# A change to a kernel

A Trainium2 kernel in raw Bass. Each change is traced through the code before it is run; then its result is given, and at the end why.

## The inputs

From the reference program:

~~~python
kernel_name = 'mk_recurrent_d1_jaxref_r8_2f2a8e'
~~~

The reference program's inputs, by name, type and shape:

~~~text
L0_attn_hidden_states: float32 [4, 256, 512]
L0_attn_W_in: float32 [2048, 512]
L0_attn_conv_w: float32 [1024, 4]
L0_attn_conv_b: float32 [1024]
L0_attn_Wx: float32 [64, 1024]
L0_attn_dt_ln_w: float32 [32]
L0_attn_b_ln_w: float32 [16]
L0_attn_c_ln_w: float32 [16]
L0_attn_Wdt: float32 [1024, 32]
L0_attn_dt_bias: float32 [1024]
L0_attn_A: float32 [1024, 16]
L0_attn_D_param: float32 [1024]
L0_attn_W_out: float32 [512, 1024]
L0_ffn_gate_w: float32 [8, 512]
L0_ffn_gate_b: float32 [8]
L0_ffn_expert_w: float32 [8, 512, 512]
L0_ffn_expert_b: float32 [8, 512]
~~~

## The kernel

This version passes the check below. Parts that the changes do not touch are left out, as marked.

~~~python
import concourse.bass as bass
from concourse import mybir
from contextlib import ExitStack
F32 = mybir.dt.float32
U32 = mybir.dt.uint32
ALU = mybir.AluOpType
ACT = mybir.ActivationFunctionType
AX = mybir.AxisListType
P = 128
BATCHES, STEPS, HID = 4, 256, 512
CHAN, STATES, TAPS, RANK = 1024, 16, 4, 32
SSM = RANK + 2 * STATES
EXPERTS = 8
TOKENS = BATCHES * STEPS
TT = TOKENS // P
TB = STEPS // P
KT = HID // P
JT = CHAN // P
UNITS = BATCHES * JT
NC = 4
CH = STATES // NC
CW = NC * STEPS
CHUNKS = UNITS * CH
GJ = 4
GW = TB * CHAN // GJ
ETILES = TT + EXPERTS - 1
SLOTS = ETILES * P
LN_EPS, RMS_EPS = 1e-5, 1e-6
PAIRS = UNITS // 2
BP = JT // 2
R_STATE, R_U, R_DELTA, R_YD = 6, 12, 4, 16
POOLED = CH - 1
PRODUCT_AHEAD = POOLED
C_ID, C_TRI, C_ONE = 0, P, 2 * P
C_GRP = 3 * P
C_IOTA = C_GRP + SSM
C_IOTA8 = C_IOTA + EXPERTS
C_STEP = C_IOTA8 + EXPERTS
C_TILE = C_STEP + EXPERTS
C_MASK = C_TILE + ETILES
C_ALL = C_MASK + EXPERTS * TT
V_TAP, V_CB, V_DTB, V_D, V_A = 0, TAPS, TAPS + 1, TAPS + 2, TAPS + 3
V_ALL = V_A + STATES
SUM = 2
U_AT = ((), (2, 4, 9, 20), (0, 3, 6, 19), (3, 15, 17, 18))
G_AT = ((3, 4), (6, 8, 11, 19), (1, 4, 10, 18), (4, 6, 13, 17))
X_AT = (0, 23, 22, 22)
SILU_AT = (6, 23, 21, 21)
E_AT = (13, 15, 18, 21, 25, 27, 30, 31, 34, 39, 42, 45, 48, 52, 56)
O_AT = ((60, 65, 74, 75), (84, 87, 90, 101), (107, 113, 119, 121))
GATHER_AT, SILU_ROWS_AT = (58, 79, 100), (62, 85, 105)
LAST_O_AT = (116, 125)
AFTER = dict(TA=1, UA=2, UC=2, GA=1, XA=1, EV=1, BA=1, OM=2,
             XS=1, XM=1, XR=2, XP=2, XN=3)
BEFORE = dict(D=7, DX=6, DE=5, DP=5, DW=4, DM=3)
XT_BEFORE, Y_AFTER, B_AFTER = 2, 1, 2
ROUTE_AT = (3, 3, 4, 4)
SCATTER_AT, SCATTER_EVERY = 5, 1
FIRST = ("XM", "XS", "UA", "FG", "OL", "E", "DP", "T", "XN", "G", "UC", "OM", "XR", "XP", "D", "XT", "X",
         "CH", "B", "LG", "U", "BL", "RT", "RO", "TA", "DE", "DW", "RP", "OF", "GA", "SC", "OA", "O", "DX", "SU",
         "OP", "LN", "XA", "Y", "BA", "BE", "DM", "EV", "OQ")
LAST = CHUNKS + SUM + Y_AFTER + 2
def timetable():
    at = {q: [] for q in range(-1, LAST + 1)}
    def put(q, *task):
        at[q].append(task)
    at[-1] = [("LN", 0), ("LN", 1), ("T", 0), ("T", 1), ("TA", 0), ("TA", 1), ("LN", 2), ("LN", 3), ("LN", 4),
              ("U", 0), ("UA", 0), ("UC", 0), ("U", 1), ("UA", 1), ("UC", 1), ("SU", 0), ("LN", 5),
              ("U", 2), ("UA", 2), ("UC", 2), ("SU", 1), ("U", 3), ("UA", 3), ("UC", 3), ("SU", 2), ("SU", 3),
              ("G", 0, 0), ("GA", 0, 0), ("LN", 6), ("LN", 7), ("X", 0), ("XS", 0), ("XM", 0), ("XR", 0),
              ("T", 2), ("XP", 0), ("TA", 2), ("XN", 0),
              ("D", 0), ("DX", 0), ("DE", 0), ("DP", 0), ("DW", 0), ("T", 3), ("LG", 0), ("LG", 1), ("DM", 0)]
    at[0] = [("TA", 3), ("G", 0, 1), ("T", 4), ("TA", 4), ("GA", 0, 1), ("T", 5), ("TA", 5),
             ("LG", 2), ("T", 6), ("TA", 6), ("T", 7), ("TA", 7), ("LG", 3), ("LG", 4)]
    at[1] = [("LG", 5)]
    at[2] = [("LG", 6), ("LG", 7)]
    for i in range(UNITS):
        put(CH * (i + 1) + SUM - 1 + Y_AFTER, "Y", i)
    for p in range(PAIRS):
        base = 2 * CH * p
        if p:
            for stage, steps in BEFORE.items():
                put(base - steps, stage, p)
        if p < PAIRS - 1:
            put(base + 2 * CH + SUM + B_AFTER, "B", p)
            put(base + 2 * CH + SUM + B_AFTER + AFTER["BA"], "BA", p)
    for b in range(BATCHES):
        base = max(b - 1, 0) * CH * JT
        for n, r in enumerate(U_AT[b]):
            p = BP * b + n
            put(base + r, "U", p)
            put(base + r + AFTER["UA"], "UA", p)
            put(base + r + AFTER["UC"], "UC", p)
        for n, r in enumerate(G_AT[b]):
            g = GJ - len(G_AT[b]) + n
            put(base + r, "G", b, g)
            put(base + r + AFTER["GA"], "GA", b, g)
        if b:
            for n in range(BP):
                put(base + SILU_AT[b], "SU", BP * b + n)
            put(base + X_AT[b], "X", b)
            for stage in ("XS", "XM", "XR", "XP", "XN"):
                put(base + X_AT[b] + AFTER[stage], stage, b)
        put(base + SILU_AT[b], "SG", b)
    for q, stage in zip(ROUTE_AT, ("CH", "RT", "RO", "RP")):
        put(q, stage)
    for n in range(TT):
        put(SCATTER_AT + n * SCATTER_EVERY // 2, "SC", n)
    for k, q in enumerate(E_AT):
        put(q - XT_BEFORE, "XT", k)
        put(q - XT_BEFORE + AFTER["XA"], "XA", k)
        put(q, "E", k)
        put(q + AFTER["EV"], "EV", k)
    for b, steps in enumerate(O_AT):
        put(GATHER_AT[b], "FG", b)
        if b == 2:
            put(GATHER_AT[b], "FG", 3)
        put(SILU_ROWS_AT[b], "SF", b)
        for n, q in enumerate(steps):
            put(q, "O", b, n // 2, n % 2)
            put(q + AFTER["OM"], "OM", b, n // 2, n % 2)
            if n % 2:
                put(q + AFTER["OM"], "OA", b, n // 2)
    end = CHUNKS + SUM + Y_AFTER
    for h, q in enumerate((end - CH, end)):
        put(q, "BL", h)
        put(q + 1, "BE", h)
    put(end - 2, "OQ")
    put(end + 1, "OL")
    put(end + 2, "OF")
    for tt in range(TB):
        put(LAST_O_AT[tt], "OP", tt)
    for q in range(1, LAST + 1):
        at[q].sort(key=lambda t: FIRST.index("SU" if t[0] in ("SG", "SF") else t[0]))
    return at
TIMES = timetable()
PLAN = [(q, TIMES[q]) for q in range(-1, LAST + 1)]
ORDER = [t for _, ts in PLAN for t in ts]
PE_KINDS = ("T", "U", "X", "XM", "D", "G", "RT", "XT", "E", "B", "O", "OP")
JOBS = [t for t in ORDER if t[0] in PE_KINDS]
BANK, BEFORE_IN_BANK, _had = {}, {}, [None, None]
for _t in JOBS:
    _b = 1 - BANK[("OP", 0)] if ("OP", 0) in BANK else len(BANK) % 2
    BANK[_t], BEFORE_IN_BANK[_t], _had[_b] = _b, _had[_b], _t
def on_vector(chunks):
    return chunks - on_gpsimd(chunks)
def on_gpsimd(chunks):
    return (chunks + CH - 1 - POOLED) // CH
def ordinal(task):
    return [t for t in ORDER if t[0] == task[0]].index(task)
def ssm_moe_program(nc, x, w_u, w_g, chan, w_x, w_dt, norm_w, gate_b, gate_w, exp_w, exp_b, w_out, consts, out):
    xs = nc.dram_tensor("tokens_by_expert", (SLOTS, HID), F32, kind="Internal").ap()
    ys = nc.dram_tensor("expert_rows", (SLOTS, HID), F32, kind="Internal").ap()
    bc = nc.dram_tensor("bc_by_state", (BATCHES, 2 * STATES * STEPS), F32, kind="Internal").ap()
    ctx = ExitStack()
    with ctx:
        def sb(name, shape, dt=F32):
            return ctx.enter_context(nc.sbuf_tensor(name, shape, dt))
        def pb(name, shape):
            return ctx.enter_context(nc.psum_tensor(name, shape, F32))
        def sem(name):
            return ctx.enter_context(nc.semaphore(name))
# ... lines 163 to 182 left out
        st = sb("st", [P, R_STATE, CW])
# ... lines 184 to 200 left out
        NE = EXPERTS * TT
# ... lines 202 to 215 left out
        ysum = yp[:, 0:TB * P].rearrange("p (t c) -> p t c", t=TB)
        l_x = [sem(f"l_x{t}") for t in range(TT)]
        l_wu = [sem(f"l_wu{j}") for j in range(JT)]
        l_cst, l_ch, l_rw, l_lnw, l_wx, l_wdt, l_gw, l_wg, l_wo = (sem(n) for n in (
            "l_cst", "l_ch", "l_rw", "l_lnw", "l_wx", "l_wdt", "l_gw", "l_wg", "l_wo"))
        l_b = [sem(f"l_b{c}") for c in range(CH)]
        l_c = [sem(f"l_c{c}") for c in range(CH)]
        l_xg = [sem(f"l_xg{s}") for s in range(2)]
        l_e = [sem(f"l_e{s}") for s in range(2)]
        l_xr = [sem(f"l_xr{t}") for t in range(TB)]
        l_fg = [sem(f"l_fg{t}") for t in range(TT)]
        s_zero, s_bc, s_scat = sem("s_zero"), sem("s_bc"), sem("s_scat")
        s_ys = sem("s_ys")
        s_out = [sem(f"s_out{t}") for t in range(TB)]
        exp_done, wb_done, pb_done, scan_done, cm_done, nsum_done = (sem(n) for n in (
            "exp_done", "wb_done", "pb_done", "scan_done", "cm_done", "nsum_done"))
        filled = {n: sem(f"filled_{n}") for n in PE_KINDS + ("LG", "BL", "OQ", "OL")}
        freed = {n: sem(f"freed_{n}") for n in PE_KINDS[:-1] + ("LG", "BL")}
        cleared, zeroed, const_half = sem("cleared"), sem("zeroed"), sem("const_half")
        var_done, rstd_done, xn_done = sem("var_done"), sem("rstd_done"), sem("xn_done")
        ua_done, tap_done = sem("ua_done"), sem("tap_done")
        silu_u, silu_g, silu_f, ud_done = sem("silu_u"), sem("silu_g"), sem("silu_f"), sem("ud_done")
        sq_done, ms_done = sem("sq_done"), sem("ms_done")
        rms_log, rms_done = sem("rms_log"), sem("rms_done")
        spx_done, spe_done, spl_done = sem("spx_done"), sem("spe_done"), sem("spl_done")
        delta_done, w_done, wp_done = sem("delta_done"), sem("w_done"), sem("wp_done")
        y_taken = sem("y_taken")
        oneh_done, routed = sem("oneh_done"), sem("routed")
        out_done, tail_mul, tail_done, chain = sem("out_done"), sem("tail_mul"), sem("tail_done"), sem("chain")
        block = ctx.enter_context(nc.Block())
        def state(q):
            return st[:, q % R_STATE, :].rearrange("p (n t) -> p n t", n=NC)
        def bank(task):
            return mp[BANK[task]]
        def pair(ring, p, size):
            at = 2 * p % size
            return ring[:, at:at + 2, :].rearrange("p u t -> p (u t)")
        last_pair = wp[:, 0:STEPS], dA[0][:, 0:STEPS]
        def rows_of(b, tt):
            return fg[:, tt, :] if b < 2 else gt[:, 0, b - 2, tt * HID:(tt + 1) * HID]
        @block.sync
        def _(sp):
            def x_tile(t):
                return x[t * P:(t + 1) * P, :]
            for t in range(2):
                sp.dma_start(xn[:, t, :], x_tile(t)).then_inc(l_x[t], 16)
            for j in range(JT):
                sp.dma_start(wu[:, j, :, :], w_u[:, j, :, :]).then_inc(l_wu[j], 16)
                if j in (1, 3, 4):
                    t = {1: 2, 3: 3, 4: 4}[j]
                    sp.dma_start(xn[:, t, :], x_tile(t)).then_inc(l_x[t], 16)
            for t in range(5, TT):
                sp.dma_start(xn[:, t, :], x_tile(t)).then_inc(l_x[t], 16)
            sp.dma_start(wg[:, :, :], w_g).then_inc(l_wg, 16)
            def store_bc(b):
                sp.wait_ge(freed["XM"], b + 1)
                sp.dma_start(bc[b].rearrange("(s t) -> s t", t=STEPS), nt[RANK:SSM, :]).then_inc(s_bc, 16)
            def load_bc(b, c, which):
                sp.wait_ge(s_bc, 16 * (b + 1))
                last = CH * JT * b - CH + c
                if which == 0:
                    if b and c == POOLED:
                        sp.wait_ge(pb_done, on_gpsimd(last + 1))
                    elif b:
                        sp.wait_ge(wb_done, on_vector(last + 1))
                    src = bc[b, c * CW:(c + 1) * CW]
                    sp.dma_start(bb[:, c * CW:(c + 1) * CW], src.partition_broadcast(P)).then_inc(l_b[c], 16)
                else:
                    if b:
                        sp.wait_ge(cm_done, last + 1)
                    src = bc[b, (CH + c) * CW:(CH + c + 1) * CW]
                    sp.dma_start(cb[:, c * CW:(c + 1) * CW], src.partition_broadcast(P)).then_inc(l_c[c], 16)
            def load_expert_tokens(k):
                if k == 0:
                    sp.wait_ge(s_scat, 16 * TT)
                if k >= 2:
                    sp.wait_ge(filled["XT"], k - 1)
                sp.dma_start(xg[:, k % 2, :], xs[k * P:(k + 1) * P, :]).then_inc(l_xg[k % 2], 16)
            def load_expert_weights(k):
                s = k % 2
                if k == 0:
                    sp.wait_ge(s_scat, 16 * TT)
                    sp.wait_ge(freed["T"], TT)
                if k >= 2:
                    sp.wait_ge(filled["E"], k - 1)
                    sp.wait_ge(freed["E"], k - 1)
                e = sp.value_load(ek[0:1, k:k + 1], min_val=0, max_val=EXPERTS - 1)
                sp.dma_start(ew[:, s, :, :], exp_w[bass.ds(e, 1), :, :, :].rearrange("o p k h -> (o p) k h")).then_inc(l_e[s], 16)
                sp.dma_start(ebr[:, s, :], exp_b[bass.ds(e, 1), :].broadcast_to([P, HID])).then_inc(l_e[s], 16)
            def store_expert_tile(k):
                sp.wait_ge(freed["E"], k + 1)
                sp.dma_start(ys[k * P:(k + 1) * P, :], yr[:, :]).then_inc(s_ys, 16)
            def load_residual(b, tt):
                if b:
                    sp.wait_ge(s_out[tt], 16 * b)
                else:
                    sp.wait_ge(s_zero, 16)
                sp.dma_start(xr[:, tt, :], x_tile(TB * b + tt)).then_inc(l_xr[tt], 16)
            store_bc(0)
            for c in range(CH):
                load_bc(0, c, 0)
            for c in range(CH):
                load_bc(0, c, 1)
            for q, tasks in PLAN[1:]:
                b, r = divmod(q, CH * JT)
                if b + 1 < BATCHES and r >= 28:
                    load_bc(b + 1, r - 28, 0)
                if 1 <= b < BATCHES and r < CH:
                    load_bc(b, r, 1)
                for t in tasks:
                    if t[0] == "XN":
                        store_bc(t[1])
                    if t == ("SC", 0):
                        load_residual(0, 0)
                        load_residual(0, 1)
                    if t == ("SC", TT - 1):
                        sp.wait_ge(routed, 1)
                        for k in range(2):
                            load_expert_tokens(k)
                            load_expert_weights(k)
                    if t[0] == "XA" and t[1] + 2 < ETILES:
                        load_expert_tokens(t[1] + 2)
                    if t[0] == "EV":
                        store_expert_tile(t[1])
                        if t[1] + 2 < ETILES:
                            load_expert_weights(t[1] + 2)
                        if t[1] == ETILES - 1:
                            sp.wait_ge(filled["E"], ETILES)
                            sp.dma_start(wo, w_out).then_inc(l_wo, 16)
                    if t[0] == "OA":
                        _, ob, tt = t
                        sp.wait_ge(out_done, TB * ob + tt + 1)
                        row = (TB * ob + tt) * P
                        sp.dma_start(out[row:row + P, :], xr[:, tt, :]).then_inc(s_out[tt], 16)
                    if t[0] == "O" and t[1] and t[2:] == (0, 0):
                        load_residual(t[1], 0)
                        load_residual(t[1], 1)
                    if t == ("OP", 1):
                        load_residual(BATCHES - 1, 0)
                        load_residual(BATCHES - 1, 1)
            for tt, done in ((1, tail_done), (0, out_done)):
                sp.wait_ge(done, 1 if tt else TB * (BATCHES - 1) + 1)
                row = (TB * (BATCHES - 1) + tt) * P
                sp.dma_start(out[row:row + P, :], xr[:, tt, :]).then_inc(s_out[tt], 16)
            for tt in range(TB):
                sp.wait_ge(s_out[tt], 16 * BATCHES)
        @block.gpsimd
        def _(pool):
            pool.memset(half[:, :], -0.5).then_inc(const_half, 1)
            pool.wait_ge(const_half, 1)
            def product(q):
                i, c = divmod(q, CH)
                pool.wait_ge(l_b[c], 16 * (i // JT + 1))
                pool.wait_ge(w_done, i // 2 + 1)
                if q >= R_STATE:
                    pool.wait_ge(nsum_done, q - R_STATE + 1)
                nc.gpsimd.tensor_tensor(state(q), wsb[:, (i % 2) * STEPS:(i % 2 + 1) * STEPS].unsqueeze(1).broadcast_to([P, NC, STEPS]),
                                        bb[:, c * CW:(c + 1) * CW].rearrange("p (n t) -> p n t", n=NC),
                                        ALU.mult).then_inc(pb_done, 1)
            for q, tasks in PLAN:
                if 0 <= q < CHUNKS:
                    i, c = divmod(q, CH)
                    pool.wait_ge(l_c[c], 16 * (i // JT + 1))
                    pool.wait_ge(scan_done, q + 1)
                    nc.gpsimd.tensor_tensor(st[:, q % R_STATE, :], st[:, q % R_STATE, :], cb[:, c * CW:(c + 1) * CW],
                                            ALU.mult).then_inc(cm_done, 1)
                    if (q + PRODUCT_AHEAD) % CH == POOLED and q + PRODUCT_AHEAD < CHUNKS:
                        product(q + PRODUCT_AHEAD)
                for t in tasks:
                    if t[0] == "LN":
                        pool.wait_ge(var_done, t[1] + 1)
                        nc.gpsimd.tensor_tensor(rstd[:, t[1]:t[1] + 1], mv[:, t[1], 1:2], half[:, 0:1],
                                                ALU.pow).then_inc(rstd_done, 1)
                    if t == ("LN", 5):
                        pool.wait_ge(zeroed, 1)
                        pool.dma_start(xs.rearrange("(k p) h -> p k h", p=P),
                                       xr[:, 0:1, :].broadcast_to([P, ETILES, HID])).then_inc(s_zero, 16)
                    if t[0] == "DP":
                        p = t[1]
                        pool.wait_ge(spl_done, p + 1)
                        pool.wait_ge(freed["D"], p + 1)
                        d = pair(dl, p, R_DELTA)
                        nc.gpsimd.tensor_tensor(d, d, spx[:, :], ALU.add).then_inc(delta_done, 1)
                    if t[0] == "DW":
                        p = t[1]
                        pool.wait_ge(delta_done, p + 1)
                        pool.wait_ge(silu_u, p + 1)
                        if p:
                            pool.wait_ge(wp_done, p)
                            pool.wait_ge(pb_done, 2 * p)
                        nc.gpsimd.tensor_tensor(wsb[:, :], pair(dl, p, R_DELTA), pair(ur, p, R_U), ALU.mult).then_inc(w_done, 1)
                    if t[0] == "SC":
                        if t[1] == 0:
                            pool.wait_ge(routed, 1)
                            pool.wait_ge(s_zero, 16)
                            pool.wait_ge(xn_done, TT)
                        pool.indirect_dma_start(xs, bass.IndirectOffsetOnAxis(ap=slot[:, t[1]:t[1] + 1], axis=0),
                                                xn[:, t[1], :], None).then_inc(s_scat, 16)
                    if t[0] == "FG":
                        b = t[1]
                        if b == 0:
                            pool.wait_ge(s_ys, 16 * ETILES)
                        if b == 1:
                            pool.wait_ge(out_done, TB * b)
                        if b == 2:
                            pool.wait_ge(y_taken, JT * (b + 1))
                        for tt in range(TB):
                            tile = TB * b + tt
                            pool.indirect_dma_start(rows_of(b, tt), None, ys,
                                                    bass.IndirectOffsetOnAxis(ap=slot[:, tile:tile + 1], axis=0)
                                                    ).then_inc(l_fg[tile], 16)
                    if t[0] == "OA":
                        _, b, tt = t
                        pool.wait_ge(freed["O"], 2 * (TB * b + tt + 1))
                        pool.wait_ge(l_xr[tt], 16 * (b + 1))
                        nc.gpsimd.tensor_tensor(xr[:, tt, :], xr[:, tt, :], rows_of(b, tt), ALU.add).then_inc(out_done, 1)
                    if t[0] == "OF":
                        pool.wait_ge(tail_mul, 1)
                        pool.wait_ge(l_xr[0], 16 * BATCHES)
                        nc.gpsimd.tensor_tensor(xr[:, 0, :], xr[:, 0, :], rows_of(BATCHES - 1, 0), ALU.add).then_inc(out_done, 1)
        @block.scalar
        def _(act):
            act.dma_start(cst[:, :], consts).then_inc(l_cst, 16)
            act.dma_start(ch[:, :, :], chan).then_inc(l_ch, 16)
            act.dma_start(wx[:, :, :], w_x).then_inc(l_wx, 16)
            act.dma_start(lnw[:, :], norm_w).then_inc(l_lnw, 16)
            act.dma_start(wdt[:, :], w_dt).then_inc(l_wdt, 16)
            act.dma_start(gw[:, :, :], gate_w).then_inc(l_gw, 16)
            act.dma_start(rw[:, :], gate_b.broadcast_to([P, EXPERTS])).then_inc(l_rw, 16)
            nc.scalar.preload_act_table_set("silu_and_others")
            act.wait_ge(l_ch, 16)
            def exps(q):
                i, c = divmod(q, CH)
                j = i % JT
                if q == 0:
                    act.wait_ge(cleared, 1)
                if c == 0:
                    act.wait_ge(delta_done, i // 2 + 1)
                if q >= 2:
                    act.wait_ge(scan_done, q - 1)
                for n in range(NC):
                    at = V_A + NC * c + n
                    last = nc.scalar.activation(dA[q % 2][:, n * STEPS + 1:(n + 1) * STEPS], dl[:, i % R_DELTA, 1:STEPS],
                                                ACT.Exp, scale=ch[:, j, at:at + 1])
                last.then_inc(exp_done, 1)
            def skip(i):
                act.wait_ge(silu_u, i // 2 + 1)
                if i >= 2:
                    act.wait_ge(nsum_done, CH * (i - 2) + 1)
                j = i % JT
                nc.scalar.activation(ud[:, i % 2, :], ur[:, i % R_U, :], ACT.Copy,
                                     scale=ch[:, j, V_D:V_D + 1]).then_inc(ud_done, 1)
            def table(name):
                nc.scalar.preload_act_table_set(name)
            silus = ("SU", "SG", "SF")
            for q, tasks in PLAN:
                if 0 <= q < CHUNKS:
                    if q == 0:
                        exps(0)
                        skip(0)
                    if q + 1 < CHUNKS:
                        exps(q + 1)
                        if (q + 1) % CH == 0:
                            skip((q + 1) // CH)
                for at, t in enumerate(tasks):
                    n = ordinal(t)
                    if q >= 0 and t[0] in silus and (not at or tasks[at - 1][0] not in silus):
                        table("silu_and_others")
                    job = {"TA": "T", "UA": "U", "XS": "X", "GA": "G", "XA": "XT", "BA": "B", "DX": "D"}.get(t[0])
                    if job:
                        act.wait_ge(filled[job], n + 1)
# ... lines 487 to 555 left out
                    after = tasks[at + 1][0] if at + 1 < len(tasks) else None
                    if q >= 0 and t[0] in silus and after not in silus or t == ("SU", BP - 1):
                        table("natural_log_exp_and_others")
                    if t[0] == "DX":
                        p = t[1]
                        if p >= R_DELTA // 2:
# ... lines 562 to 573 left out
                        last.then_inc(freed["D"], 1)
                    if t[0] == "DM" and t[1]:
                        p = t[1]
                        act.wait_ge(w_done, p + 1)
                        act.wait_ge(wb_done, on_vector(2 * CH * p))
                        nc.scalar.activation(wp[:, :], wsb[:, :], ACT.Copy).then_inc(wp_done, 1)
                    if t[0] == "DE":
                        p = t[1]
                        act.wait_ge(spx_done, p + 1)
# ... lines 583 to 586 left out
        def _(dve):
            links = [0]
            def link(ins):
                links[0] += 1
                ins.then_inc(chain, 1)
                dve.wait_ge(chain, links[0])
            nc.vector.memset(xr[:, 0, :], 0.0).then_inc(zeroed, 1)
            for s in range(2):
                last = nc.vector.memset(dA[s][:, 0:CW].rearrange("p (n t) -> p n t", n=NC)[:, :, 0:1], 0.0)
            last.then_inc(cleared, 1)
            def product(q):
                i, c = divmod(q, CH)
                dve.wait_ge(l_b[c], 16 * (i // JT + 1))
                dve.wait_ge(wp_done, i // 2 + 1)
                if q >= R_STATE:
                    dve.wait_ge(nsum_done, q - R_STATE + 1)
                nc.vector.tensor_tensor(state(q), wp[:, (i % 2) * STEPS:(i % 2 + 1) * STEPS].unsqueeze(1).broadcast_to([P, NC, STEPS]),
                                        bb[:, c * CW:(c + 1) * CW].rearrange("p (n t) -> p n t", n=NC),
                                        ALU.mult).then_inc(wb_done, 1)
            def scan(q):
                dve.wait_ge(exp_done, q + 1)
                if q % CH == POOLED:
                    dve.wait_ge(pb_done, on_gpsimd(q + 1))
                else:
                    dve.wait_ge(wb_done, on_vector(q + 1))
                nc.vector.tensor_tensor_scan(st[:, q % R_STATE, :], dA[q % 2][:, :], st[:, q % R_STATE, :], 0.0,
                                             ALU.mult, ALU.add).then_inc(scan_done, 1)
            def layernorm(t):
                dve.wait_ge(l_x[t], 16)
                link(nc.vector.bn_stats(stats[:, t, :], xn[:, t, :]))
                link(nc.vector.bn_aggr(mv[:, t, :], stats[:, t, :]))
                nc.vector.tensor_scalar(mv[:, t, 1:2], mv[:, t, 1:2], LN_EPS, None, ALU.add).then_inc(var_done, 1)
                dve.wait_ge(rstd_done, t + 1)
                nc.vector.tensor_scalar(xn[:, t, :], xn[:, t, :], mv[:, t, 0:1], rstd[:, t:t + 1],
                                        ALU.subtract, ALU.mult).then_inc(xn_done, 1)
            def conv(p, m):
                dve.wait_ge(ua_done, p + 1)
                for k in range(1, TAPS):
                    for h in range(2):
                        j = (2 * p + h) % JT
                        o = ur[:, (2 * p + h) % R_U, :]
                        if k > 1:
                            dve.wait_ge(tap_done, 2 * (TAPS - 2) * p + 2 * (k - 2) + h + 1)
                        ins = nc.vector.scalar_tensor_tensor(out=o[:, k:STEPS], in0=m[:, h * STEPS:(h + 1) * STEPS - k],
                                                             scalar=ch[:, j, TAPS - 1 - k:TAPS - k],
                                                             in1=o[:, k:STEPS], op0=ALU.mult, op1=ALU.add)
                        if k < TAPS - 1:
                            ins.then_inc(tap_done, 1)
                ins.then_inc(freed["U"], 1)
            def choose(m):
                def v(a):
                    return a[:, :].rearrange("p (t e) -> p t e", e=EXPERTS)
                def by_expert(a):
                    return a.unsqueeze(1).broadcast_to([P, TT, EXPERTS])
                def by_tile(a):
                    return a.unsqueeze(2).broadcast_to([P, TT, EXPERTS])
                nc.vector.tensor_tensor(v(lg), m[:, 0:NE].rearrange("p (t e) -> p t e", e=EXPERTS),
                                        by_expert(rw[:, :]), ALU.add).then_inc(freed["LG"], 1)
                dve.wait_ge(freed["LG"], 1)
                link(nc.vector.tensor_reduce(s8[:, 0, :], v(lg), AX.X, ALU.max))
                link(nc.vector.tensor_tensor(v(eq), v(lg), by_tile(s8[:, 0, :]), ALU.is_equal))
                link(nc.vector.scalar_tensor_tensor(out=v(eq), in0=v(eq), scalar=-float(EXPERTS),
                                                    in1=by_expert(cst[:, C_IOTA8:C_IOTA8 + EXPERTS]),
                                                    op0=ALU.mult, op1=ALU.add))
                link(nc.vector.tensor_reduce(s8[:, 1, :], v(eq), AX.X, ALU.min))
                nc.vector.tensor_tensor(v(oneh), by_expert(cst[:, C_IOTA:C_IOTA + EXPERTS]), by_tile(s8[:, 1, :]),
                                        ALU.is_equal).then_inc(oneh_done, 1)
            def route(m):
                nc.vector.tensor_copy(cnt[:, :], m[:, 0:2 * NE]).then_inc(freed["RT"], 1)
                dve.wait_ge(freed["RT"], 1)
                et = "p (e t) -> p e t"
                link(nc.vector.tensor_copy(tot[:, :].rearrange(et, e=EXPERTS),
                                           cnt[:, NE:2 * NE].rearrange("p (t e) -> p e t", e=EXPERTS)))
                link(nc.vector.tensor_tensor_scan(inc[:, :], cst[:, C_MASK:C_MASK + NE], tot[:, :], 0.0,
                                                  ALU.mult, ALU.add))
                link(nc.vector.tensor_tensor(tot[:, :], inc[:, :], tot[:, :], ALU.subtract))
                count = inc[:, :].rearrange(et, e=EXPERTS)[:, :, TT - 1:TT].broadcast_to([P, EXPERTS, TT])
                steps = cst[:, C_STEP:C_STEP + TT].unsqueeze(1).broadcast_to([P, EXPERTS, TT])
                link(nc.vector.tensor_tensor(eq[:, :].rearrange(et, e=EXPERTS), count, steps, ALU.is_gt))
                link(nc.vector.tensor_reduce(s8[:, 2, :], eq[:, :].rearrange(et, e=EXPERTS), AX.X, ALU.add))
                link(nc.vector.tensor_tensor_scan(s8[:, 3, :], cst[:, C_ONE:C_ONE + EXPERTS], s8[:, 2, :], 0.0,
                                                  ALU.mult, ALU.add))
                link(nc.vector.tensor_tensor(s8[:, 4, :], s8[:, 3, :], s8[:, 2, :], ALU.subtract))
                link(nc.vector.tensor_scalar(s8[:, 4, :], s8[:, 4, :], float(P), None, ALU.mult))
            def place():
                te = "p (t e) -> p t e"
                rank = eq[:, :].rearrange(te, e=EXPERTS)
                link(nc.vector.tensor_tensor(rank, cnt[:, 0:NE].rearrange(te, e=EXPERTS),
                                             tot[:, :].rearrange("p (e t) -> p t e", e=EXPERTS), ALU.add))
                link(nc.vector.tensor_tensor(rank, rank, s8[:, 4, :].unsqueeze(1).broadcast_to([P, TT, EXPERTS]), ALU.add))
                link(nc.vector.tensor_tensor(eq[:, :], eq[:, :], oneh[:, :], ALU.mult))
                link(nc.vector.tensor_reduce(s8[:, 5, :], rank, AX.X, ALU.add))
                link(nc.vector.tensor_copy(slot[:, :], s8[:, 5, :]))
                cmp = big[:, :].rearrange("p (k e) -> p k e", e=EXPERTS)
                link(nc.vector.tensor_tensor(cmp, s8[:, 3, :].unsqueeze(1).broadcast_to([P, ETILES, EXPERTS]),
                                             cst[:, C_TILE:C_TILE + ETILES].unsqueeze(2).broadcast_to([P, ETILES, EXPERTS]),
                                             ALU.is_le))
                link(nc.vector.tensor_reduce(lg[:, 0:ETILES], cmp, AX.X, ALU.add))
                nc.vector.tensor_scalar(ek[:, :], lg[:, 0:ETILES], float(EXPERTS - 1), None, ALU.min).then_inc(routed, 1)
            def first_delta_u():
                dve.wait_ge(delta_done, 1)
                dve.wait_ge(silu_u, 1)
                nc.vector.tensor_tensor(wp[:, :], pair(dl, 0, R_DELTA), pair(ur, 0, R_U), ALU.mult).then_inc(wp_done, 1)
            for q, tasks in PLAN:
                if 0 <= q < CHUNKS:
                    if q == 0:
                        product(0)
                    scan(q)
                    if q == 0:
                        product(1)
                    if q + 2 < CHUNKS and (q + 2) % CH != POOLED:
                        product(q + 2)
                for t in tasks:
                    n = ordinal(t)
                    job = {"UC": "U", "XR": "XM", "RO": "RT", "EV": "E", "OM": "O"}.get(t[0])
                    if job:
                        dve.wait_ge(filled[job], n + 1)
                        m = bank((job,) + t[1:])
                    if t[0] == "LN":
                        layernorm(t[1])
                    if t[0] == "UC":
                        if n == 0:
                            dve.wait_ge(l_ch, 16)
                        conv(n, m)
                    if t[0] == "XR":
                        nc.vector.tensor_scalar(sq[:, :], m[0:SSM, 0:STEPS], RMS_EPS, None, ALU.add).then_inc(ms_done, 1)
                    if t[0] == "XN":
                        if n == 0:
                            dve.wait_ge(l_lnw, 16)
                            link(nc.vector.tensor_scalar(lnw[:, :], lnw[:, :], -0.5, None, ALU.mult))
                        dve.wait_ge(rms_done, n + 1)
                        dve.wait_ge(freed["X"], n + 1)
                        m = bank(("XM", t[1]))
                        r = m[0:SSM, STEPS:2 * STEPS]
                        link(nc.vector.scalar_tensor_tensor(out=r, in0=m[0:SSM, 0:STEPS], scalar=RMS_EPS, in1=sq,
                                                            op0=ALU.add, op1=ALU.mult))
                        link(nc.vector.tensor_tensor(r, r, sq, ALU.mult))
                        link(nc.vector.scalar_tensor_tensor(out=r, in0=r, scalar=-3.0, in1=sq, op0=ALU.add, op1=ALU.mult))
                        nc.vector.scalar_tensor_tensor(out=nt[:, :], in0=r, scalar=lnw[:, 0:1], in1=nt[:, :],
                                                       op0=ALU.mult, op1=ALU.mult).then_inc(freed["XM"], 1)
                    if t[0] == "CH":
                        dve.wait_ge(l_cst, 16)
                        dve.wait_ge(l_rw, 16)
                        dve.wait_ge(filled["LG"], TT)
                        choose(logits)
                    if t[0] == "RO":
                        route(m)
                    if t[0] == "RP":
                        place()
                    if t == ("DM", 0):
                        first_delta_u()
                    if t[0] == "Y":
                        i = t[1]
                        b, j = divmod(i, JT)
                        dve.wait_ge(nsum_done, CH * (i + 1))
                        dve.wait_ge(silu_g, b + 1)
                        if i >= 2:
                            dve.wait_ge(filled["B"], i // 2)
                        nc.vector.tensor_tensor(ygt[:, i % 2, :, :], ysum, gt[:, b % 2, :, j * P:(j + 1) * P],
                                                ALU.mult).then_inc(y_taken, 1)
                    if t[0] == "EV":
                        if n:
                            dve.wait_ge(s_ys, 16 * n)
                        nc.vector.tensor_tensor(yr[:, :], m[:, 0:HID], ebr[:, n % 2, :],
                                                ALU.add).then_inc(freed["E"], 1)
                    if t[0] == "OM":
                        _, b, tt, h = t
                        cols = slice(h * STEPS, (h + 1) * STEPS)
                        dve.wait_ge(silu_f, min(b, 2) + 1)
                        f = rows_of(b, tt)[:, cols]
                        nc.vector.tensor_tensor(f, m[:, 0:STEPS], f, ALU.mult).then_inc(freed["O"], 1)
                    if t[0] == "OF":
                        dve.wait_ge(filled["OL"], 1)
                        dve.wait_ge(silu_f, 3)
                        for tt in range(TB):
                            f = rows_of(BATCHES - 1, tt)
                            nc.vector.tensor_tensor(f, bank(("OP", tt))[:, 0:HID], f, ALU.mult).then_inc(tail_mul, 1)
                        dve.wait_ge(tail_mul, TB)
                        dve.wait_ge(l_xr[1], 16 * BATCHES)
                        nc.vector.tensor_tensor(xr[:, 1, :], xr[:, 1, :], f, ALU.add).then_inc(tail_done, 1)
        @block.tensor
        def _(pe):
            def mm(o, l, r, start, stop):
                return nc.tensor.matmul(o, l, r, start=start, stop=stop, skip_group_check=True)
            def flip(o, src, start=True, stop=True):
                return nc.tensor.matmul(o, src, ident, is_transpose=True, start=start, stop=stop, skip_group_check=True)
            def sum_states(q):
                i, c = divmod(q, CH)
                if c == 0:
                    pe.wait_ge(ud_done, i + 1)
                    if i:
                        pe.wait_ge(y_taken, i)
                    else:
                        pe.wait_ge(freed["LG"], 1)
                    for tt in range(TB):
                        flip(ysum[:, tt, :], ud[:, i % 2, tt * P:(tt + 1) * P], start=(tt == 0), stop=False)
                pe.wait_ge(cm_done, q + 1)
                for n in range(NC):
                    for tt in range(TB):
                        at = n * STEPS + tt * P
                        last = flip(ysum[:, tt, :], st[:, q % R_STATE, at:at + P], start=False,
                                    stop=(c == CH - 1 and n == NC - 1))
                last.then_inc(nsum_done, 1)
            pe.wait_ge(l_cst, 16)
            for q, tasks in PLAN:
                sum_last = (q - SUM) % CH == 0
                if not sum_last and 0 <= q - SUM < CHUNKS:
                    sum_states(q - SUM)
                for t in tasks:
                    if t[0] not in filled:
                        continue
                    n = ordinal(t)
                    if t in BANK:
                        before = BEFORE_IN_BANK[t]
                        if before:
# ... lines 802 to 892 left out
                    if t[0] in ("OP", "OQ", "OL"):
# ... lines 894 to 902 left out
                        for tt, tiles in parts:
                            for j in tiles:
                                last = mm(bank(("OP", tt))[:, 0:HID],
                                          yd[:, (JT * (BATCHES - 1) + j) % R_YD, tt * P:(tt + 1) * P],
                                          wo[:, j, :], j == 0, j == JT - 1)
                    last.then_inc(filled[t[0]], 1)
                if sum_last and 0 <= q - SUM < CHUNKS:
                    sum_states(q - SUM)
def constants():
# ... lines 912 to 924 left out
def kernel(**inputs):
# ... lines 926 to 929 left out
    def tiled(a, tiles):
        return a.reshape(tiles, P, -1).transpose(1, 0, 2)
# ... lines 932 to 951 left out
    args = [nc.dram_tensor(k, v.shape, mybir.dt.from_np(v.dtype), kind="ExternalInput").ap() for k, v in arrays.items()]
    out = nc.dram_tensor("out", (TOKENS, HID), F32, kind="ExternalOutput").ap()
    ssm_moe_program(nc, *args, out)
    r = run_bass_kernel_spmd(nc, [arrays], core_ids=[0])
    return r.results[0]["out"].reshape(BATCHES, STEPS, HID)
~~~

## The check

Each version is built for the chip and then run in the instruction-level simulator with its race detector on. The run must end, and the outputs must be finite and agree with the reference within bounds. A version can fail by a data race, a semaphore race, a deadlock, NaN or inf, wrong values, a read of memory that it has not written, or a refusal by the build. The simulator fills memory that was never written with NaN and refuses most reads of bytes that still belong to an earlier tile.

## Change 1, to the kernel above

~~~diff
--- before.py
+++ after.py
@@ -29,8 +29,9 @@
 PAIRS = UNITS // 2
 BP = JT // 2
 R_STATE, R_U, R_DELTA, R_YD = 6, 12, 4, 16
-POOLED = CH - 1
-PRODUCT_AHEAD = POOLED
+POOLED = 1
+PRODUCT_AHEAD = 3
+B_LOAD_AT = (27, 27, 29, 30)
 C_ID, C_TRI, C_ONE = 0, P, 2 * P
 C_GRP = 3 * P
 C_IOTA = C_GRP + SSM
@@ -52,7 +53,7 @@
 LAST_O_AT = (116, 125)
 AFTER = dict(TA=1, UA=2, UC=2, GA=1, XA=1, EV=1, BA=1, OM=2,
              XS=1, XM=1, XR=2, XP=2, XN=3)
-BEFORE = dict(D=7, DX=6, DE=5, DP=5, DW=4, DM=3)
+BEFORE = dict(D=8, DX=7, DE=6, DP=6, DW=5, DM=3)
 XT_BEFORE, Y_AFTER, B_AFTER = 2, 1, 2
 ROUTE_AT = (3, 3, 4, 4)
 SCATTER_AT, SCATTER_EVERY = 5, 1
@@ -318,8 +319,9 @@
                 load_bc(0, c, 1)
             for q, tasks in PLAN[1:]:
                 b, r = divmod(q, CH * JT)
-                if b + 1 < BATCHES and r >= 28:
-                    load_bc(b + 1, r - 28, 0)
+                for c in range(CH):
+                    if b + 1 < BATCHES and r == B_LOAD_AT[c]:
+                        load_bc(b + 1, c, 0)
                 if 1 <= b < BATCHES and r < CH:
                     load_bc(b, r, 1)
                 for t in tasks:
@@ -375,6 +377,8 @@
             for q, tasks in PLAN:
                 if 0 <= q < CHUNKS:
                     i, c = divmod(q, CH)
+                    if q == 0:
+                        product(POOLED)
                     pool.wait_ge(l_c[c], 16 * (i // JT + 1))
                     pool.wait_ge(scan_done, q + 1)
                     nc.gpsimd.tensor_tensor(st[:, q % R_STATE, :], st[:, q % R_STATE, :], cb[:, c * CW:(c + 1) * CW],
~~~

### Trace

1. Hunks in order.
 - Constants: `POOLED` goes from 3 to 1, `PRODUCT_AHEAD` is the number 3, and `B_LOAD_AT` is new. Touched: which engine writes each `st` slot, the counts `pb_done` and `wb_done`, and `on_vector`/`on_gpsimd`.
 - `BEFORE`: D, DX, DE, DP, DW each move one step earlier; DM stays at 3. Touched: the PE bank order, `spx`, `dl`, `wsb`.
 - sync loop: B loads of the next batch at r = 27, 27, 29, 30. Touched: `bb`, `l_b[c]`.
 - gpsimd loop: at q = 0 a new `product(POOLED)`, which writes `state(1)` and increments `pb_done`.

2. Counts. `on_gpsimd(chunks)` is now (chunks + 2)//4: chunks 1 gives 0, 2 gives 1, 6 gives 2, 128 gives 32. GpSimd products: q = 0 issues product(1). After that the test `(q + 3) % 4 == 1` holds at q = 2, 6, ..., 122, giving products 5, 9, ..., 125. That is 32 in all, each with the ordinal that `scan` expects from `pb_done`.

3. Vector products. The lines are
 `if q == 0: product(0)`, `scan(q)`, `if q == 0: product(1)`, `if q + 2 < CHUNKS and (q + 2) % CH != POOLED: product(q + 2)`.
 With POOLED = 1, the last test gives 2, 3, 4, skips 5, gives 6, 7, 8, skips 9, and so on. But the literal `product(1)` at q = 0 is not touched by any hunk. Vector therefore still computes chunk 1, which GpSimd now also computes.

4. Question: is Vector's product(1) ordered with GpSimd's product(1)? Both write `state(1)`, that is `st[:, 1, :]`.
 - GpSimd's waits: `l_b[1] >= 16` and `w_done >= 1`; q = 1 is below R_STATE, so there is no `nsum_done` wait. `w_done` 1 comes from its own DW 0. None of these depends on Vector's product(1).
 - Vector's waits: `l_b[1] >= 16` and `wp_done >= 1`, the latter from `first_delta_u` on Vector itself. Before it stands scan(0), which waits `exp_done >= 1` and `wb_done >= 1`. The Exp of chunk 0 waits `cleared` and `delta_done`, and `delta_done` 1 comes from DP 0, which precedes GpSimd's product(1). No wait on `pb_done` comes before Vector's product(1).
 - The first `pb_done >= 1` wait on Vector is in scan(1), after that write.
 So neither write waits on the other: two engines write the same SBUF bytes unordered. The Trainium skill says engines run in parallel and meet only through semaphores. The values are delta times u times B in both cases, so they would agree, but the accesses still race.

5. Does scan(1) suffer as well? For its product it waits only `pb_done >= 1`, so it no longer names Vector's own product(1). Vector's product(2) lies between them on the queue. The pair in step 4 exists without this one.

6. Effect of the extra increment on `wb_done`. Vector increments for 0, 1, 2, 3, 4, 6, 7, ..., one more than `on_vector` assumes.
 - DM 1 on ScalarE waits `wb_done >= on_vector(8)` = 8 - 2 = 6. The sixth increment is product(6), so product(7) may still read `wp` while `wp[:, :]` is overwritten. That is a second data race, at about q = 5.
 - load_bc(1, 0, 0) has last = 28 and waits on_vector(29) = 29 - 7 = 22. Actual increments through chunk 27 are 28 - 7 + 1 = 22. The DMA may overwrite `bb` columns of c = 0 while product(28) reads them.
 - scan(2) waits 2, which product(1) satisfies before product(2) completes; the queue has scan(1) between them.
 All of these waits can only pass early, so the surplus creates no stall.

7. B loads. For b = 0, r = 27 comes after `store_bc(1)`, issued at XN, q = 23 + 3 = 26; the load's `s_bc >= 32` can be met. The c = 1 load has last = 29 and waits `pb_done >= on_gpsimd(30)` = 8; the eighth GpSimd product is 29, issued at q = 26. The next reader is product(33), issued by GpSimd at q = 30, with `l_b[1] >= 32`. product(32) on Vector at q = 30 waits `l_b[0]`, loaded at r = 27. product(34) at q = 32 reads c = 2, loaded at 29, and product(35) at q = 33 reads c = 3, loaded at 30. No cycle appears.

8. Earlier DW. DW p runs at 8p - 5 and waits `pb_done >= 2p`. For p = 1: at q = 3 it needs 2, and products 1 and 5 were issued at q = 0 and q = 2. For p = 4: at q = 27 it needs 8, and product(29) came at q = 26. GpSimd's next reader of the new `wsb`, product(33) at q = 30, waits `w_done >= 9` for unit 8, pair index 4, in fact i//2 + 1.
 Correction: i = 8 gives `w_done >= 5`, which DW 4 at q = 27 supplies. The 9 was wrong. The last, DW 15 at q = 115, needs 30, and product(117) was issued at q = 114. This closes.

9. Earlier D, tightest place p = 4: D now at q = 24, while XN 1 is at q = 26. If D waits for XN (its lines are left out), PE stands after sum_states(22), with `nsum_done` = 23. Vector must reach XN at q = 26: product(28) needs 28 - 6 + 1 = 23, which is met. Y 5 is also at q = 26 and needs 24, but `FIRST` puts XN before Y. ScalarE at q = 25 has XP before DX 4, and exps(26) before them. XM at q = 24 precedes D. No cycle is visible. D 1 lands at the end of q = 0, and its operand stages for batch 0 ran at q = -1.

10. Weighing. The timetable, load and DW moves hold in the printed lines. The leftover `product(1)` on Vector is met first: at q = 0 it and GpSimd's new `product(POOLED)` write `st` slot 1 with no semaphore path in either direction, on every schedule. The `wp` and `bb` races from the surplus `wb_done` come later and are of the same kind. The forecast is a data race reported by the detector on the chunk 1 state slot.

Verdict before the run: it fails with a data race (chance of passing: 3 in 100).

### Result

The version failed with a data race.

~~~text
RaceCondition: Single-core race (core 0)
WRITE(st) without proper synchronization with prior op WRITE(st) which is Pool instruction #18, but this WRITE is only synchronized with Pool instructions through #16.
Prior Instruction I-604 :  PL TensorTensor wait:S[w_done]>=1 out=[dt.float32@st_set+1024:[[6144, 128], [1, 1024]]] in=[dt.float32@wsb_set:[[512, 128], [0, 4], [1, 256]], dt.float32@bb_set+1024:[[4096, 128], [1, 1024]]] op=AluOpType.mult  update:S[pb_done]++1
Current Instruction I-2779 : DVE TensorTensor wait:S[wp_done]>=1 out=[dt.float32@st_set+1024:[[6144, 128], [1, 1024]]] in=[dt.float32@wp_set:[[512, 128], [0, 4], [1, 256]], dt.float32@bb_set+1024:[[4096, 128], [1, 1024]]] op=AluOpType.mult  update:S[wb_done]++1
~~~

## Trying a fix

Step 4 found this. `I-604` is GpSimd's `product(POOLED)` and `I-2779` Vector's leftover `product(1)`, both writing `st` slot 1; step 6's surplus `wb_done` has the same source. Chunk 1 needs one owner: GpSimd, as `on_gpsimd(2)` = 1 assumes, so Vector's call goes.

~~~diff
--- before.py
+++ after.py
@@ -697,6 +697,4 @@
                         product(0)
                     scan(q)
-                    if q == 0:
-                        product(1)
                     if q + 2 < CHUNKS and (q + 2) % CH != POOLED:
                         product(q + 2)
~~~

Vector then issues products 0, 2, 3, 4, 6 onward, so the second `wb_done` increment is product(2), as `scan(2)` expects; DM 1's 6 means product(7), and 22 at the first B reload means product(28). Slot 1 has one writer, which `scan(1)` awaits through `pb_done`. The risk is a second fault from the earlier `D` stages or in left-out waits; the printed order shows no cycle, so a pass is likely. Chance of passing: 86 in 100.

The patched version passed the check.

The pass confirms that deleting the two lines cures the fault, within the simulator; the patched version was not run on a chip. In the try, "Slot 1 has one writer" holds only for the product of chunk 1: VectorE's `scan(1)` and `product(7)`, for example, write that slot too. No printed wait is added and no part of the change is given up. No other printed line needs mending at `POOLED = 1`; the literal `product(0)` remains right only while chunk 0 is VectorE's. No run tested the earlier loads or the `BEFORE` stages alone.

## Why change 1 failed

The deciding rule comes from the message and the code: two engines' writes to the same bytes need a semaphore path between them. The Trainium skill's overview calls unsynchronised access a real hazard. With `POOLED` at 3, chunk 1 had VectorE as its only product writer.

The two products carry equal values, and `scan(1)` comes after both, so that pair alone is likely benign. The surplus `wb_done` is not: it leaves `wp` free to be overwritten under product(7). By the code a chip could be harmed too (not run).

The trace in hindsight. Step 4 decided it, on the leftover call noticed in step 3. One claim of step 6 is false: `load_bc(1, 0, 0)` cannot overwrite `bb` under product(28). It also waits `s_bc >= 32`, which needs `store_bc(1)`, which waits for `freed["XM"]` from XN 1 at q = 26, and XN 1 stands behind product(28) in VectorE's queue.

The `bb` fault arises at other loads: `load_bc(2, 0, 0)` at q = 59 waits `on_vector(61)` = 46, which the failing version meets at product(59), and XN 2 at q = 57 comes before product(60) at q = 58. The `wp` fault of step 6 and this `bb` fault are therefore real by count, though not reported. The patched version has neither, since removing `product(1)` removes the surplus.

Step 9 rests partly on left-out lines: the operands of D and ScalarE's XP work are not printed. The pass settles, for the simulator, its question of a cycle.

To carry over. When a constant that assigns chunks to engines changes, list every call that issues a chunk, literal start-up calls included, and check that each chunk's product is issued once, or that two writes of it are ordered by a semaphore path, and that each engine's semaphore count still equals its counting function.
